# Extending the one-hot matmul lookup from four to eight embedding fields, with later table loads and a changed SBUF layout

A Trainium2 kernel in raw Bass, reviewed for correctness before it was run.

## The reference

~~~python
import numpy as np
import jax
import jax.numpy as jnp
def _softmax(x, axis=-1):
    return jax.nn.softmax(x, axis=axis)
def _gelu(x):
    return jax.nn.gelu(x, approximate=True)
def _silu(x):
    return jax.nn.silu(x)
def _sigmoid(x):
    return jax.nn.sigmoid(x)
def _layernorm(x, axis=-1, eps=1e-05):
    m = jnp.mean(x, axis=axis, keepdims=True)
    v = jnp.var(x, axis=axis, keepdims=True)
    return (x - m) / jnp.sqrt(v + eps)
def _scatter_add(tgt, idx, src, axis=0):
    return tgt.at[idx].add(src)
def _segment_sum(src, seg, n):
    return jax.ops.segment_sum(src, seg, n)
kernel_name = 'mk_dlrm_tower_d1_rec_r8_516cde'
def setup_inputs(seed: int=0):
    np.random.seed(seed)
    _w = jnp.asarray
    def _rec_inputs():
        import jax
        import jax.numpy as jnp
        _tk = jax.random.key(seed)
        dense_ctx = jax.random.normal(jax.random.fold_in(_tk, 190), (512, 16), jnp.float32)
        ids = jnp.stack([jax.random.randint(jax.random.fold_in(_tk, 200 + f), (512,), 0, v, jnp.int32) for f, v in enumerate([1000, 1000, 1250, 1000, 1000, 125000, 12500, 1000, 12500, 125000, 125000, 12500, 1000, 1000, 1250, 1250, 12500, 1000, 12500, 12500, 1250, 1000, 1000, 1000, 12500, 1250, 1000, 1250, 1000, 1000, 1000, 1000, 1000, 1000, 1250, 1250, 1000, 1000, 12500, 1000])], axis=1)
        tbl_0 = 0.05 * jax.random.normal(jax.random.fold_in(_tk, 500 + 0), (1000, 64), jnp.float32)
        tbl_1 = 0.05 * jax.random.normal(jax.random.fold_in(_tk, 500 + 1), (1000, 64), jnp.float32)
        tbl_2 = 0.05 * jax.random.normal(jax.random.fold_in(_tk, 500 + 2), (1250, 64), jnp.float32)
        tbl_3 = 0.05 * jax.random.normal(jax.random.fold_in(_tk, 500 + 3), (1000, 64), jnp.float32)
        tbl_4 = 0.05 * jax.random.normal(jax.random.fold_in(_tk, 500 + 4), (1000, 64), jnp.float32)
        tbl_5 = 0.05 * jax.random.normal(jax.random.fold_in(_tk, 500 + 5), (125000, 64), jnp.float32)
        tbl_6 = 0.05 * jax.random.normal(jax.random.fold_in(_tk, 500 + 6), (12500, 64), jnp.float32)
        tbl_7 = 0.05 * jax.random.normal(jax.random.fold_in(_tk, 500 + 7), (1000, 64), jnp.float32)
        tbl_8 = 0.05 * jax.random.normal(jax.random.fold_in(_tk, 500 + 8), (12500, 64), jnp.float32)
        tbl_9 = 0.05 * jax.random.normal(jax.random.fold_in(_tk, 500 + 9), (125000, 64), jnp.float32)
        tbl_10 = 0.05 * jax.random.normal(jax.random.fold_in(_tk, 500 + 10), (125000, 64), jnp.float32)
        tbl_11 = 0.05 * jax.random.normal(jax.random.fold_in(_tk, 500 + 11), (12500, 64), jnp.float32)
        tbl_12 = 0.05 * jax.random.normal(jax.random.fold_in(_tk, 500 + 12), (1000, 64), jnp.float32)
        tbl_13 = 0.05 * jax.random.normal(jax.random.fold_in(_tk, 500 + 13), (1000, 64), jnp.float32)
        tbl_14 = 0.05 * jax.random.normal(jax.random.fold_in(_tk, 500 + 14), (1250, 64), jnp.float32)
        tbl_15 = 0.05 * jax.random.normal(jax.random.fold_in(_tk, 500 + 15), (1250, 64), jnp.float32)
        tbl_16 = 0.05 * jax.random.normal(jax.random.fold_in(_tk, 500 + 16), (12500, 64), jnp.float32)
        tbl_17 = 0.05 * jax.random.normal(jax.random.fold_in(_tk, 500 + 17), (1000, 64), jnp.float32)
        tbl_18 = 0.05 * jax.random.normal(jax.random.fold_in(_tk, 500 + 18), (12500, 64), jnp.float32)
        tbl_19 = 0.05 * jax.random.normal(jax.random.fold_in(_tk, 500 + 19), (12500, 64), jnp.float32)
        tbl_20 = 0.05 * jax.random.normal(jax.random.fold_in(_tk, 500 + 20), (1250, 64), jnp.float32)
        tbl_21 = 0.05 * jax.random.normal(jax.random.fold_in(_tk, 500 + 21), (1000, 64), jnp.float32)
        tbl_22 = 0.05 * jax.random.normal(jax.random.fold_in(_tk, 500 + 22), (1000, 64), jnp.float32)
        tbl_23 = 0.05 * jax.random.normal(jax.random.fold_in(_tk, 500 + 23), (1000, 64), jnp.float32)
        tbl_24 = 0.05 * jax.random.normal(jax.random.fold_in(_tk, 500 + 24), (12500, 64), jnp.float32)
        tbl_25 = 0.05 * jax.random.normal(jax.random.fold_in(_tk, 500 + 25), (1250, 64), jnp.float32)
        tbl_26 = 0.05 * jax.random.normal(jax.random.fold_in(_tk, 500 + 26), (1000, 64), jnp.float32)
        tbl_27 = 0.05 * jax.random.normal(jax.random.fold_in(_tk, 500 + 27), (1250, 64), jnp.float32)
        tbl_28 = 0.05 * jax.random.normal(jax.random.fold_in(_tk, 500 + 28), (1000, 64), jnp.float32)
        tbl_29 = 0.05 * jax.random.normal(jax.random.fold_in(_tk, 500 + 29), (1000, 64), jnp.float32)
        tbl_30 = 0.05 * jax.random.normal(jax.random.fold_in(_tk, 500 + 30), (1000, 64), jnp.float32)
        tbl_31 = 0.05 * jax.random.normal(jax.random.fold_in(_tk, 500 + 31), (1000, 64), jnp.float32)
        tbl_32 = 0.05 * jax.random.normal(jax.random.fold_in(_tk, 500 + 32), (1000, 64), jnp.float32)
        tbl_33 = 0.05 * jax.random.normal(jax.random.fold_in(_tk, 500 + 33), (1000, 64), jnp.float32)
        tbl_34 = 0.05 * jax.random.normal(jax.random.fold_in(_tk, 500 + 34), (1250, 64), jnp.float32)
        tbl_35 = 0.05 * jax.random.normal(jax.random.fold_in(_tk, 500 + 35), (1250, 64), jnp.float32)
        tbl_36 = 0.05 * jax.random.normal(jax.random.fold_in(_tk, 500 + 36), (1000, 64), jnp.float32)
        tbl_37 = 0.05 * jax.random.normal(jax.random.fold_in(_tk, 500 + 37), (1000, 64), jnp.float32)
        tbl_38 = 0.05 * jax.random.normal(jax.random.fold_in(_tk, 500 + 38), (12500, 64), jnp.float32)
        tbl_39 = 0.05 * jax.random.normal(jax.random.fold_in(_tk, 500 + 39), (1000, 64), jnp.float32)
        _rk = jax.random.fold_in(_tk, 7)
        W_top1 = 0.0354441 * jax.random.normal(jax.random.fold_in(_tk, 801), (796, 512), jnp.float32)
        W_top2 = 0.0441942 * jax.random.normal(jax.random.fold_in(_tk, 802), (512, 256), jnp.float32)
        W_top3 = 0.0625 * jax.random.normal(jax.random.fold_in(_tk, 803), (256, 1), jnp.float32)
        b_top1 = jnp.zeros((512,), jnp.float32)
        b_top2 = jnp.zeros((256,), jnp.float32)
        return (dense_ctx, ids, tbl_0, tbl_1, tbl_2, tbl_3, tbl_4, tbl_5, tbl_6, tbl_7, tbl_8, tbl_9, tbl_10, tbl_11, tbl_12, tbl_13, tbl_14, tbl_15, tbl_16, tbl_17, tbl_18, tbl_19, tbl_20, tbl_21, tbl_22, tbl_23, tbl_24, tbl_25, tbl_26, tbl_27, tbl_28, tbl_29, tbl_30, tbl_31, tbl_32, tbl_33, tbl_34, tbl_35, tbl_36, tbl_37, tbl_38, tbl_39, W_top1, b_top1, W_top2, b_top2, W_top3)
    dense_ctx, ids, tbl_0, tbl_1, tbl_2, tbl_3, tbl_4, tbl_5, tbl_6, tbl_7, tbl_8, tbl_9, tbl_10, tbl_11, tbl_12, tbl_13, tbl_14, tbl_15, tbl_16, tbl_17, tbl_18, tbl_19, tbl_20, tbl_21, tbl_22, tbl_23, tbl_24, tbl_25, tbl_26, tbl_27, tbl_28, tbl_29, tbl_30, tbl_31, tbl_32, tbl_33, tbl_34, tbl_35, tbl_36, tbl_37, tbl_38, tbl_39, W_top1, b_top1, W_top2, b_top2, W_top3 = _rec_inputs()
    def _L0_rec_setup():
        import jax, jax.numpy as jnp
        import numpy as np
        def _pair_indices(num_fields):
            i_idx, j_idx = np.triu_indices(num_fields, k=1)
            return (jnp.asarray(i_idx), jnp.asarray(j_idx))
        key = jax.random.key(seed)
        k1, k2 = jax.random.split(key)
        B, F, D = (256, 40, 64)
        P = F * (F - 1) // 2
        x = jax.random.normal(k1, (B, F, D), dtype=jnp.float32)
        W = jax.random.normal(k2, (P, D, D), dtype=jnp.float32) * (1.0 / np.sqrt(D))
        return {'x': x, 'W': W}
    _L0_rec_all = _L0_rec_setup()
    _L0_rec_in = {k: v for k, v in _L0_rec_all.items() if k in ('W',)}
    del _L0_rec_all
    return {'dense_ctx': dense_ctx, 'ids': ids, 'tbl_0': tbl_0, 'tbl_1': tbl_1, 'tbl_2': tbl_2, 'tbl_3': tbl_3, 'tbl_4': tbl_4, 'tbl_5': tbl_5, 'tbl_6': tbl_6, 'tbl_7': tbl_7, 'tbl_8': tbl_8, 'tbl_9': tbl_9, 'tbl_10': tbl_10, 'tbl_11': tbl_11, 'tbl_12': tbl_12, 'tbl_13': tbl_13, 'tbl_14': tbl_14, 'tbl_15': tbl_15, 'tbl_16': tbl_16, 'tbl_17': tbl_17, 'tbl_18': tbl_18, 'tbl_19': tbl_19, 'tbl_20': tbl_20, 'tbl_21': tbl_21, 'tbl_22': tbl_22, 'tbl_23': tbl_23, 'tbl_24': tbl_24, 'tbl_25': tbl_25, 'tbl_26': tbl_26, 'tbl_27': tbl_27, 'tbl_28': tbl_28, 'tbl_29': tbl_29, 'tbl_30': tbl_30, 'tbl_31': tbl_31, 'tbl_32': tbl_32, 'tbl_33': tbl_33, 'tbl_34': tbl_34, 'tbl_35': tbl_35, 'tbl_36': tbl_36, 'tbl_37': tbl_37, 'tbl_38': tbl_38, 'tbl_39': tbl_39, 'W_top1': W_top1, 'b_top1': b_top1, 'W_top2': W_top2, 'b_top2': b_top2, 'W_top3': W_top3, 'L0_rec_W': _L0_rec_in['W']}
def reference(dense_ctx, ids, tbl_0, tbl_1, tbl_2, tbl_3, tbl_4, tbl_5, tbl_6, tbl_7, tbl_8, tbl_9, tbl_10, tbl_11, tbl_12, tbl_13, tbl_14, tbl_15, tbl_16, tbl_17, tbl_18, tbl_19, tbl_20, tbl_21, tbl_22, tbl_23, tbl_24, tbl_25, tbl_26, tbl_27, tbl_28, tbl_29, tbl_30, tbl_31, tbl_32, tbl_33, tbl_34, tbl_35, tbl_36, tbl_37, tbl_38, tbl_39, W_top1, b_top1, W_top2, b_top2, W_top3, L0_rec_W):
    import jax
    import jax.numpy as jnp
    def _L0_rec_ref(x, W):
        import jax, jax.numpy as jnp
        import numpy as np
        def _pair_indices(num_fields):
            i_idx, j_idx = np.triu_indices(num_fields, k=1)
            return (jnp.asarray(i_idx), jnp.asarray(j_idx))
        B, F, D = x.shape
        i_idx, j_idx = _pair_indices(F)
        vi = x[:, i_idx, :]
        vj = x[:, j_idx, :]
        viW = jnp.einsum('bpd,pde->bpe', vi, W)
        out = jnp.einsum('bpe,bpe->bp', viW, vj)
        return out
    e = jnp.stack([tbl_0[ids[:, 0]], tbl_1[ids[:, 1]], tbl_2[ids[:, 2]], tbl_3[ids[:, 3]], tbl_4[ids[:, 4]], tbl_5[ids[:, 5]], tbl_6[ids[:, 6]], tbl_7[ids[:, 7]], tbl_8[ids[:, 8]], tbl_9[ids[:, 9]], tbl_10[ids[:, 10]], tbl_11[ids[:, 11]], tbl_12[ids[:, 12]], tbl_13[ids[:, 13]], tbl_14[ids[:, 14]], tbl_15[ids[:, 15]], tbl_16[ids[:, 16]], tbl_17[ids[:, 17]], tbl_18[ids[:, 18]], tbl_19[ids[:, 19]], tbl_20[ids[:, 20]], tbl_21[ids[:, 21]], tbl_22[ids[:, 22]], tbl_23[ids[:, 23]], tbl_24[ids[:, 24]], tbl_25[ids[:, 25]], tbl_26[ids[:, 26]], tbl_27[ids[:, 27]], tbl_28[ids[:, 28]], tbl_29[ids[:, 29]], tbl_30[ids[:, 30]], tbl_31[ids[:, 31]], tbl_32[ids[:, 32]], tbl_33[ids[:, 33]], tbl_34[ids[:, 34]], tbl_35[ids[:, 35]], tbl_36[ids[:, 36]], tbl_37[ids[:, 37]], tbl_38[ids[:, 38]], tbl_39[ids[:, 39]]], axis=1)
    z = _L0_rec_ref(e, L0_rec_W)
    z = z.reshape(z.shape[0], -1)
    h = jnp.concatenate([z, dense_ctx], axis=1)
    h = jnp.maximum(h @ W_top1 + b_top1, 0.0)
    h = jnp.maximum(h @ W_top2 + b_top2, 0.0)
    y = h @ W_top3
    return y
_drawn_inputs = setup_inputs
def setup_inputs(seed=0):
    import zlib
    import numpy as np
    out = dict(_drawn_inputs(seed))
    spreads = {'b_top1': (0.0, 0.1), 'b_top2': (0.0, 0.1)}
    factors = {}
    for name, (base, spread) in spreads.items():
        noise = np.random.default_rng([zlib.crc32(name.encode()), seed]).standard_normal(out[name].shape)
        drawn = base * np.exp(spread * noise) if base else spread * noise
        out[name] = jnp.asarray(drawn.astype(out[name].dtype))
    for name, factor in factors.items():
        out[name] = (out[name] * factor).astype(out[name].dtype)
    return out
~~~

## The kernel before

This version passed the check below.

~~~python
from contextlib import ExitStack
import numpy as np
import concourse.bass as bass
from concourse import mybir
ALU = mybir.AluOpType
ACT = mybir.ActivationFunctionType
F32 = mybir.dt.float32
F32R = mybir.dt.float32r
I32 = mybir.dt.int32
P = 128
B = 512
BT = B // P
F = 40
D = 64
NP = F // 2
N_DENSE = 16
N1, N2 = 512, 256
M1, M2 = N1 // P, N2 // P
ONE_HOT_PAIRS = (0, 2)
ONE_HOT_FIELDS = (0, 1, 3, 4)
TABLE_ROWS = 1000
TK = 8
CHUNK = 8
W_SLOTS = 6
Y_SLOTS = 3
G_UNITS = 12
ROW_SLOTS = 6
ROUND = 4
BANK_ROUNDS = 8
SUM_LAG = 3
MIX_SLOTS = 2
LEADS = {2: 0, 3: 1, 4: 1, 5: 1, 6: 2}
LEAD = 3
PARTIAL_PAIRS = 2
PARTIAL_EVERY = 6
SPACER = 128
def plan_order():
    one_hot, others = list(ONE_HOT_FIELDS), [f for f in range(F) if f not in ONE_HOT_FIELDS]
    return [(one_hot if p // 2 in ONE_HOT_PAIRS else others).pop(0) for p in range(F)]
ORDER = plan_order()
GATHERED = [k for k in range(NP) if k not in ONE_HOT_PAIRS]
LOOKED_UP = [2 * k + h for k in ONE_HOT_PAIRS for h in range(2)]
def plan_units():
    units, first = [], {}
    for k in range(1, NP):
        first[k] = len(units)
        cross = [("cross", m, k) for m in range(k)]
        if k % 4 == 3:
            cross.insert(min(k, 6), ("inner", k // 4))
        units += cross
    return units, first
UNITS, FIRST = plan_units()
STEPS = len(UNITS)
CHUNKS = -(-STEPS // CHUNK)
ROUNDS = -(-STEPS // ROUND)
BANKS = -(-ROUNDS // BANK_ROUNDS)
LAST_UNITS = STEPS - ROUND * BANK_ROUNDS * (BANKS - 1)
assert LAST_UNITS <= ROUND and STEPS == 195
FIRST_LATE = 2 * PARTIAL_PAIRS
DENSE_ROW = 4
INNER_AT = {u[1]: s for s, u in enumerate(UNITS) if u[0] == "inner"}
def pairs_of(s):
    unit = UNITS[s]
    if unit[0] == "cross":
        _, m, k = unit
        return [(h, h, hh, 2 * m + h, 2 * k + hh) for h in range(2) for hh in range(2)]
    a = 4 * unit[1]
    return [(1 - n % 2, n // 2, n % 2, 2 * (a + n) + 1 - n % 2, 2 * (a + n) + n % 2) for n in range(4)]
def w_columns(s, bank, half):
    at = bank if UNITS[s][0] == "inner" else half
    return slice(D * at, D * at + D)
def z_row(s, bank, half):
    r = s // ROUND
    return r // BANK_ROUNDS, 32 * (s % ROUND) + 4 * (r % BANK_ROUNDS) + 2 * bank + half
def plan_jobs():
    jobs_at = [[] for _ in range(STEPS)]
    jobs_at[0] = [("look", 0), ("look", 1), ("turn", 1)]
    for k in range(2, NP):
        at = FIRST[k] - LEADS.get(k, LEAD)
        jobs_at[at] += [("look", 2 * k), ("look", 2 * k + 1)] if k in ONE_HOT_PAIRS else [("turn", k)]
    for q, s in INNER_AT.items():
        jobs_at[max(FIRST[4 * q + 3], s - 4)].append(("mix", q))
    for pair in range(PARTIAL_PAIRS):
        start = ROUND * BANK_ROUNDS * 2 * (pair + 1) + SUM_LAG + 4
        for m in range(M1):
            jobs_at[start + PARTIAL_EVERY * m].append(("partial", pair, m))
    return jobs_at
JOBS_AT = plan_jobs()
JOBS = [job for at in JOBS_AT for job in at]
TURNS = [job for job in JOBS if job[0] in ("look", "turn", "partial")]
TURN_SEQ = {job: n for n, job in enumerate(TURNS)}
EARLY_TURNS = sum(job[0] != "mix" for job in JOBS_AT[0])
TURN_BANK = [2 * Y_SLOTS - n if n < EARLY_TURNS else 2 * Y_SLOTS for n in range(len(TURNS))]
ON_DVE = [job[0] == "look" or (job[0] == "partial" and job[1] > 0) for job in TURNS]
LOOKS = [job[1] for job in TURNS if job[0] == "look"]
assert LOOKS == LOOKED_UP
def round_at(s):
    r, rest = divmod(s - SUM_LAG - (ROUND - 1), ROUND)
    return r if rest == 0 and r >= 0 else None
def dlrm_tower(nc, ids, ids_one_hot, row_numbers, small_tables, tables, dense_t, w_units, w1, b1, w2, b2, w3, out):
    ctx = ExitStack()
    with ctx:
        def sb(name, shape, dt=F32):
            return ctx.enter_context(nc.sbuf_tensor(name, shape, dt))
        def ps(name, shape):
            return ctx.enter_context(nc.psum_tensor(name, shape, F32))
        def sem(name):
            return ctx.enter_context(nc.semaphore(name))
        ids_sb = sb("ids_sb", [P, BT, F], I32)
        ident = sb("ident", [P, P])
        selector = sb("selector", [P, 62])
        rows = sb("rows", [P, ROW_SLOTS, BT, 2 * D])
        x = sb("x", [P, NP, B])
        numbers = sb("numbers", [P, TK])
        ids_all = sb("ids_all", [P, 2, B], I32)
        table = sb("table", [P, 2, TK * D])
        table_parts = sb("table_parts", [P, 2, TK, 2 * D], F32R)
        w_sb = sb("w_sb", [P, W_SLOTS, CHUNK * P])
        prod = sb("prod", [P, 2 * G_UNITS, B])
        z_sb = sb("z_sb", [P, BANKS, B])
        w3_sb = sb("w3_sb", [P, M2])
        b1_sb = sb("b1_sb", [P, M1])
        b2_sb = sb("b2_sb", [P, M2])
        spacer = sb("spacer", [P, SPACER])
        with nc.sbuf_tensor("one_hot", [P, 2, TK, B], F32R) as one_hot:
            pass
        w1_sb = sb("w1_sb", [P, BANKS, N1])
        w2_sb = sb("w2_sb", [P, M1, N2])
        partial_sb = sb("partial_sb", [P, M1 - 1, B])
        x_mix = sb("x_mix", [P, MIX_SLOTS, 2, B])
        partial = [partial_sb[:, m, :] for m in range(M1 - 1)] + [z_sb[:, 0, :]]
        h1_sb = prod[:, 0:M1, :]
        h2_sb = prod[:, M1:M1 + M2, :]
        y_sb = prod[0:1, M1 + M2, :]
        y_ps = ps("y_ps", [P, Y_SLOTS, 2, B])
        z_ps = ps("z_ps", [P, B])
        t_ps = ps("t_ps", [P, B])[:]
        def turn_ps(n):
            bank = TURN_BANK[n]
            return t_ps if bank == 2 * Y_SLOTS else y_ps[:, bank // 2, bank % 2, :]
        h1_ps = [y_ps[:, m // 2, m % 2, :] for m in range(M1)]
        h2_ps = [y_ps[:, 2, m, :] for m in range(M2)]
        out_ps = t_ps[0:1, :]
        ids_loaded = sem("ids_loaded")
        gathered = [sem(f"gathered{s}") for s in range(ROW_SLOTS)]
        w_loaded = [sem(f"w_loaded{s}") for s in range(W_SLOTS)]
        table_loaded = [sem(f"table_loaded{s}") for s in range(2)]
        numbers_loaded = sem("numbers_loaded")
        w1_loaded = sem("w1_loaded")
        mlp_loaded = sem("mlp_loaded")
        dense_loaded = sem("dense_loaded")
        ident_zeroed = sem("ident_zeroed")
        ident_ready = sem("ident_ready")
        spaced = sem("spaced")
        selector_zeroed = sem("selector_zeroed")
        selector_ready = sem("selector_ready")
        z_zeroed = sem("z_zeroed")
        table_high = sem("table_high")
        one_hot_made = sem("one_hot_made")
        turned = sem("turned")
        high_copied = sem("high_copied")
        turn_on_act = sem("turn_on_act")
        turn_on_dve = sem("turn_on_dve")
        mixed = sem("mixed")
        y_ready = sem("y_ready")
        prod_ready = sem("prod_ready")
        round_summed = sem("round_summed")
        z_saved = sem("z_saved")
        h1_summed = sem("h1_summed")
        h1_added = sem("h1_added")
        h1_ready = sem("h1_ready")
        h2_summed = sem("h2_summed")
        h2_ready = sem("h2_ready")
        out_summed = sem("out_summed")
        out_ready = sem("out_ready")
        out_stored = sem("out_stored")
        def wait_turn_done(eng, n):
            if ON_DVE[n]:
                eng.wait_ge(turn_on_dve, sum(ON_DVE[:n + 1]))
            else:
                eng.wait_ge(turn_on_act, n + 1 - sum(ON_DVE[:n + 1]))
        def wait_x(eng, k):
            if k in ONE_HOT_PAIRS:
                wait_turn_done(eng, TURN_SEQ["look", 2 * k + 1])
            else:
                wait_turn_done(eng, TURN_SEQ["turn", k])
        block = ctx.enter_context(nc.Block())
        @block.sync
        def _(sp):
            def load_weights(c):
                if c >= W_SLOTS:
                    sp.wait_ge(y_ready, CHUNK * (c - W_SLOTS + 1))
                sp.dma_start(w_sb[:, c % W_SLOTS, :], w_units[c]).then_inc(w_loaded[c % W_SLOTS], 16)
            def load_table(n):
                if n >= 2:
                    sp.wait_ge(one_hot_made, 2 * (n - 1))
                sp.dma_start(ids_all[:, n % 2, :],
                             ids_one_hot[n:n + 1, :].to_broadcast([P, B])).then_inc(table_loaded[n % 2], 16)
                sp.dma_start(table[:, n % 2, :], small_tables[n]).then_inc(table_loaded[n % 2], 16)
            sp.dma_start(ids_sb[:], ids.rearrange("(t p) f -> p t f", p=P)).then_inc(ids_loaded, 16)
            sp.dma_start(numbers[:], row_numbers).then_inc(numbers_loaded, 16)
            load_table(0)
            load_table(1)
            load_weights(0)
            load_table(2)
            load_table(3)
            for c in range(1, CHUNKS):
                load_weights(c)
                if c == 5:
                    sp.wait_ge(z_zeroed, 1)
                    sp.dma_start(z_sb[DENSE_ROW:DENSE_ROW + N_DENSE, BANKS - 1, :],
                                 dense_t).then_inc(dense_loaded, 16)
                if c == 6:
                    sp.dma_start(w1_sb[:], w1).then_inc(w1_loaded, 16)
                if c == 8:
                    sp.dma_start(w2_sb[:], w2).then_inc(mlp_loaded, 16)
                    sp.dma_start(w3_sb[:], w3).then_inc(mlp_loaded, 16)
                    sp.dma_start(b1_sb[:], b1).then_inc(mlp_loaded, 16)
                    sp.dma_start(b2_sb[:], b2).then_inc(mlp_loaded, 16)
            sp.wait_ge(out_ready, 1)
            sp.dma_start(out.rearrange("b o -> o b"), y_sb).then_inc(out_stored, 16)
            sp.wait_ge(out_stored, 16)
        @block.gpsimd
        def _(pool):
            pool.memset(ident[:], 0.0).then_inc(ident_zeroed, 1)
            pool.wait_ge(ident_zeroed, 1)
            pool.affine_select(out=ident[:], in_=ident[:], compare_op=ALU.not_equal, fill=1.0, base=0,
                               pattern=[[-1, P]], channel_multiplier=1).then_inc(ident_ready, 1)
            pool.wait_ge(ids_loaded, 16)
            for n, k in enumerate(GATHERED):
                if n >= ROW_SLOTS:
                    pool.wait_ge(turned, TURN_SEQ["turn", GATHERED[n - ROW_SLOTS]] + 1)
                for h in range(2):
                    f = ORDER[2 * k + h]
                    for bt in range(BT):
                        if (at := 2 * BT * n + BT * h + bt) > 0:
                            pool.memset(spacer[:], 0.0).then_inc(spaced, 1)
                            pool.wait_ge(spaced, at)
                        pool.indirect_dma_start(
                            rows[:, n % ROW_SLOTS, bt, h * D:(h + 1) * D], None, tables[f],
                            bass.IndirectOffsetOnAxis(ap=ids_sb[:, bt, f:f + 1], axis=0),
                        ).then_inc(gathered[n % ROW_SLOTS], 16)
        @block.scalar
        def _(act):
            def high_table(n):
                act.wait_ge(table_loaded[n % 2], 32 * (n // 2 + 1))
                if n >= 2:
                    act.wait_ge(turned, TURN_SEQ["look", LOOKS[n - 2]] + 1)
                own = D * (n % 2)
                act.activation(table_parts[:, n % 2, :, own:own + D],
                               table[:, n % 2, :].rearrange("p (k d) -> p k d", d=D),
                               ACT.Copy).then_inc(table_high, 1)
            def copy_turn(job):
                n = TURN_SEQ[job]
                if job[0] == "partial" and job[1]:
                    return
                act.wait_ge(turned, n + 1)
                if job[0] == "look":
                    k, h = divmod(job[1], 2)
                    own = slice(D * h, D * h + D)
                    act.activation(x[own, k, :], turn_ps(n)[own, :], ACT.Copy).then_inc(high_copied, 1)
                elif job[0] == "turn":
                    act.activation(x[:, job[1], :], turn_ps(n), ACT.Copy).then_inc(turn_on_act, 1)
                else:
                    act.activation(partial[job[2]], turn_ps(n), ACT.Copy).then_inc(turn_on_act, 1)
            def mix(q):
                if q >= MIX_SLOTS:
                    act.wait_ge(prod_ready, INNER_AT[q - MIX_SLOTS] + 1)
                for n in range(4):
                    k, own = 4 * q + n, slice(D * (n % 2), D * (n % 2) + D)
                    wait_x(act, k)
                    act.activation(x_mix[own, q % MIX_SLOTS, n // 2, :], x[own, k, :],
                                   ACT.Copy).then_inc(mixed, 1)
            def save_bank(r):
                act.wait_ge(round_summed, r + 1)
                act.activation(z_sb[:, r // BANK_ROUNDS, :], z_ps[:], ACT.Copy).then_inc(z_saved, 1)
            high_table(0)
            high_table(1)
            for s in range(STEPS):
                for job in JOBS_AT[s]:
                    if job[0] == "mix":
                        mix(job[1])
                    else:
                        copy_turn(job)
                        if job[0] == "look" and LOOKS.index(job[1]) + 2 < len(LOOKS):
                            high_table(LOOKS.index(job[1]) + 2)
                if (r := round_at(s)) is not None and r % BANK_ROUNDS == BANK_ROUNDS - 1:
                    save_bank(r)
            for r in range(BANK_ROUNDS - 1, ROUNDS, BANK_ROUNDS):
                if ROUND * r + ROUND - 1 + SUM_LAG >= STEPS:
                    save_bank(r)
            act.wait_ge(round_summed, ROUNDS)
            act.wait_ge(dense_loaded, 16)
            for c in range(LAST_UNITS):
                act.activation(z_sb[32 * c:32 * c + 4, BANKS - 1, :], z_ps[32 * c:32 * c + 4, :],
                               ACT.Copy).then_inc(z_saved, 1)
            act.wait_ge(mlp_loaded, 64)
            for m in range(M1):
                act.wait_ge(h1_added, m + 1)
                act.activation(h1_sb[:, m, :], partial[m], ACT.Relu, bias=b1_sb[:, m:m + 1]).then_inc(h1_ready, 1)
            for m in range(M2):
                act.wait_ge(h2_summed, m + 1)
                act.activation(h2_sb[:, m, :], h2_ps[m], ACT.Relu, bias=b2_sb[:, m:m + 1]).then_inc(h2_ready, 1)
            act.wait_ge(out_summed, 1)
            act.activation(y_sb, out_ps, ACT.Copy).then_inc(out_ready, 1)
        @block.vector
        def _(dve):
            dve.memset(selector[:], 0.0).then_inc(selector_zeroed, 1)
            dve.memset(z_sb[:, BANKS - 1, :], 0.0).then_inc(z_zeroed, 1)
            dve.wait_ge(selector_zeroed, 1)
            for n in range(2):
                dve.memset(selector[D * n:D * n + D, 30 + n:31 + n], 1.0).then_inc(selector_ready, 1)
            def compare_ids(n):
                own, other = D * (n % 2), D * (1 - n % 2)
                dve.wait_ge(table_high, n + 1)
                dve.tensor_tensor(table_parts[:, n % 2, :, other:other + D],
                                  table[:, n % 2, :].rearrange("p (k d) -> p k d", d=D),
                                  table_parts[:, n % 2, :, own:own + D].bitcast(F32), ALU.subtract)
                if n == 0:
                    dve.wait_ge(numbers_loaded, 16)
                for k in range(TK):
                    ins = dve.tensor_scalar(one_hot[:, n % 2, k, :], ids_all[:, n % 2, :],
                                            numbers[:, k:k + 1], None, ALU.is_equal)
                    if k % (TK // 2) == TK // 2 - 1:
                        ins.then_inc(one_hot_made, 1)
            def fold(p):
                k, h = divmod(p, 2)
                own, other = slice(D * h, D * h + D), slice(D - D * h, P - D * h)
                dve.wait_ge(high_copied, LOOKS.index(p) + 1)
                dve.tensor_tensor(x[own, k, :], turn_ps(TURN_SEQ["look", p])[other, :], x[own, k, :],
                                  ALU.add).then_inc(turn_on_dve, 1)
            def add_partial(job):
                n = TURN_SEQ[job]
                dve.wait_ge(turned, n + 1)
                dve.tensor_tensor(partial[job[2]], turn_ps(n), partial[job[2]], ALU.add).then_inc(turn_on_dve, 1)
            def multiply(s):
                if s >= G_UNITS:
                    dve.wait_ge(round_summed, (s - G_UNITS) // ROUND + 1)
                unit = UNITS[s]
                if unit[0] == "cross":
                    if unit[1] == 0:
                        wait_x(dve, unit[2])
                    leaf = x[:, unit[2]:unit[2] + 1, :].to_broadcast([P, 2, B])
                else:
                    dve.wait_ge(mixed, 4 * unit[1] + 4)
                    leaf = x_mix[:, unit[1] % MIX_SLOTS, :, :]
                at = 2 * (s % G_UNITS)
                dve.wait_ge(y_ready, s + 1)
                dve.tensor_tensor(prod[:, at:at + 2, :], y_ps[:, s % Y_SLOTS], leaf, ALU.mult).then_inc(prod_ready, 1)
            compare_ids(0)
            compare_ids(1)
            for s in range(STEPS):
                for job in JOBS_AT[s]:
                    if job[0] == "look":
                        fold(job[1])
                        if LOOKS.index(job[1]) + 2 < len(LOOKS):
                            compare_ids(LOOKS.index(job[1]) + 2)
                    elif job[0] == "partial" and job[1]:
                        add_partial(job)
                multiply(s)
            for m in range(M1):
                dve.wait_ge(h1_summed, m + 1)
                dve.tensor_tensor(partial[m], h1_ps[m], partial[m], ALU.add).then_inc(h1_added, 1)
        @block.tensor
        def _(pe):
            def look_up(p, dst):
                n = LOOKS.index(p)
                for k in range(TK):
                    if k % (TK // 2) == 0:
                        pe.wait_ge(one_hot_made, 2 * n + 1 + k // (TK // 2))
                    ins = pe.matmul(dst, table_parts[:, n % 2, k, :], one_hot[:, n % 2, k, :],
                                    start=(k == 0), stop=(k == TK - 1))
                ins.then_inc(turned, 1)
            def turn(job):
                n = TURN_SEQ[job]
                dst = turn_ps(n)
                if TURN_BANK[n] in TURN_BANK[:n]:
                    wait_turn_done(pe, max(i for i in range(n) if TURN_BANK[i] == TURN_BANK[n]))
                if job[0] == "look":
                    look_up(job[1], dst)
                elif job[0] == "turn":
                    at = GATHERED.index(job[1])
                    pe.wait_ge(gathered[at % ROW_SLOTS], 16 * 2 * BT * (at // ROW_SLOTS + 1))
                    for bt in range(BT):
                        ins = pe.transpose(dst[:, P * bt:P * bt + P], rows[:, at % ROW_SLOTS, bt, :], ident[:])
                    ins.then_inc(turned, 1)
                else:
                    _, pair, m = job
                    if m == 0:
                        if pair == 0:
                            pe.wait_ge(w1_loaded, 16)
                        pe.wait_ge(z_saved, 2 * pair + 2)
                    for b in (2 * pair, 2 * pair + 1):
                        ins = pe.matmul(dst, w1_sb[:, b, P * m:P * m + P], z_sb[:, b, :],
                                        start=(b % 2 == 0), stop=(b % 2 == 1))
                    ins.then_inc(turned, 1)
            def multiply(s):
                unit, c = UNITS[s], s // CHUNK
                if s % CHUNK == 0:
                    pe.wait_ge(w_loaded[c % W_SLOTS], 16 * (c // W_SLOTS + 1))
                if s >= Y_SLOTS:
                    pe.wait_ge(prod_ready, s - Y_SLOTS + 1)
                elif any(bank // 2 == s for bank in TURN_BANK[:EARLY_TURNS]):
                    wait_turn_done(pe, max(n for n in range(EARLY_TURNS) if TURN_BANK[n] // 2 == s))
                at, slot = P * (s % CHUNK), s % Y_SLOTS
                low, high = slice(0, D), slice(D, P)
                if unit[0] == "cross":
                    _, m, k = unit
                    if m == 0:
                        wait_x(pe, k)
                    if k == 1:
                        wait_x(pe, 0)
                    for h, own in enumerate((low, high)):
                        ins = pe.matmul(y_ps[:, slot, h, :], w_sb[own, c % W_SLOTS, at:at + P], x[own, m, :],
                                        start=True, stop=True)
                    ins.then_inc(y_ready, 1)
                    return
                for own, into, first in ((low, high, 1), (high, low, 0)):
                    for bank in range(2):
                        k = 4 * unit[1] + 2 * bank + first
                        ins = pe.matmul(y_ps[into, slot, bank, :],
                                        w_sb[own, c % W_SLOTS, at + D * bank:at + D * bank + D], x[own, k, :],
                                        start=True, stop=True)
                ins.then_inc(y_ready, 1)
            def sum_round(r):
                units = range(ROUND * r, min(ROUND * r + ROUND, STEPS))
                pe.wait_ge(prod_ready, units[-1] + 1)
                if r == 0:
                    pe.wait_ge(selector_ready, 2)
                elif r % BANK_ROUNDS == 0:
                    pe.wait_ge(z_saved, r // BANK_ROUNDS)
                row = 4 * (r % BANK_ROUNDS)
                for n in range(2):
                    for u in units:
                        last = n == 1 and (r % BANK_ROUNDS == BANK_ROUNDS - 1 or u + ROUND >= STEPS)
                        q = 32 * (u % ROUND)
                        ins = pe.matmul(z_ps[q:q + 32, :], selector[:, 30 - row - 2 * n:62 - row - 2 * n],
                                        prod[:, 2 * (u % G_UNITS) + n, :],
                                        start=(n == 0 and row == 0), stop=last)
                ins.then_inc(round_summed, 1)
            def first_layer(b, m):
                if m == 0:
                    pe.wait_ge(z_saved, b + 1 if b < BANKS - 1 else b + LAST_UNITS)
                return pe.matmul(h1_ps[m], w1_sb[:, b, P * m:P * m + P], z_sb[:, b, :],
                                 start=(b == FIRST_LATE), stop=(b == BANKS - 1))
            pe.wait_ge(ident_ready, 1)
            for s in range(STEPS):
                for job in JOBS_AT[s]:
                    if job[0] != "mix":
                        turn(job)
                multiply(s)
                if (r := round_at(s)) is not None:
                    sum_round(r)
            for r in range(ROUNDS - 1):
                if ROUND * r + ROUND - 1 + SUM_LAG >= STEPS:
                    sum_round(r)
            assert STEPS % Y_SLOTS == 0
            pe.wait_ge(prod_ready, STEPS - 2)
            for m in range(2):
                first_layer(FIRST_LATE, m)
            sum_round(ROUNDS - 1)
            pe.wait_ge(prod_ready, STEPS)
            for b in range(FIRST_LATE, BANKS):
                for m in range(2 if b == FIRST_LATE else 0, M1):
                    ins = first_layer(b, m)
                    if b == BANKS - 1:
                        ins.then_inc(h1_summed, 1)
            pe.wait_ge(mlp_loaded, 64)
            for k in range(M1):
                pe.wait_ge(h1_ready, k + 1)
                for m in range(M2):
                    ins = pe.matmul(h2_ps[m], w2_sb[:, k, P * m:P * m + P], h1_sb[:, k, :],
                                    start=(k == 0), stop=(k == M1 - 1))
                    if k == M1 - 1:
                        ins.then_inc(h2_summed, 1)
            for k in range(M2):
                pe.wait_ge(h2_ready, k + 1)
                ins = pe.matmul(out_ps, w3_sb[:, k:k + 1], h2_sb[:, k, :], start=(k == 0), stop=(k == M2 - 1))
            ins.then_inc(out_summed, 1)
def pair_numbers():
    return {p: n for n, p in enumerate(zip(*np.triu_indices(F, k=1)))}
def lay_out_units(w):
    number = pair_numbers()
    laid = np.zeros((CHUNKS, P, CHUNK, P), w.dtype)
    for s in range(STEPS):
        for rows, bank, half, i, j in pairs_of(s):
            i, j = ORDER[i], ORDER[j]
            m = w[number[(i, j)]] if i < j else w[number[(j, i)]].T
            laid[s // CHUNK, D * rows:D * rows + D, s % CHUNK, w_columns(s, bank, half)] = m
    return laid.reshape(CHUNKS, P, CHUNK * P)
def lay_out_top1(w):
    number = pair_numbers()
    laid = np.zeros((P, BANKS, N1), w.dtype)
    for s in range(STEPS):
        for _, bank, half, i, j in pairs_of(s):
            z_bank, row = z_row(s, bank, half)
            i, j = ORDER[i], ORDER[j]
            laid[row, z_bank] = w[number[(min(i, j), max(i, j))]]
    laid[DENSE_ROW:DENSE_ROW + N_DENSE, BANKS - 1] = w[len(number):]
    return laid
def lay_out_table(t):
    laid = np.zeros((P * TK, D), t.dtype)
    laid[:TABLE_ROWS] = t
    return laid.reshape(P, TK * D)
def kernel(**inputs):
    import concourse.bacc as _bacc
    from concourse.bass_utils import run_bass_kernel_spmd as _run
    a = {name: np.ascontiguousarray(x) for name, x in inputs.items()}
    gathered = [f for f in range(F) if f not in ONE_HOT_FIELDS]
    arrays = {
        "in_ids": a["ids"],
        "in_ids_one_hot": np.ascontiguousarray(a["ids"][:, ONE_HOT_FIELDS].T),
        "in_row_numbers": np.arange(P * TK, dtype=np.float32).reshape(P, TK),
        "in_small_tables": np.stack([lay_out_table(a[f"tbl_{f}"]) for f in ONE_HOT_FIELDS]),
        **{f"in_tbl_{f}": a[f"tbl_{f}"] for f in gathered},
        "in_dense_t": np.ascontiguousarray(a["dense_ctx"].T),
        "in_w_units": lay_out_units(a["L0_rec_W"]),
        "in_w1": lay_out_top1(a["W_top1"]),
        "in_b1": np.ascontiguousarray(a["b_top1"].reshape(M1, P).T),
        "in_w2": np.ascontiguousarray(a["W_top2"].reshape(M1, P, N2).transpose(1, 0, 2)),
        "in_b2": np.ascontiguousarray(a["b_top2"].reshape(M2, P).T),
        "in_w3": np.ascontiguousarray(a["W_top3"].reshape(M2, P).T),
    }
    nc = _bacc.Bacc("TRN2", target_bir_lowering=False, num_devices=1)
    ap = {name: nc.dram_tensor(name, x.shape, mybir.dt.from_np(x.dtype), kind="ExternalInput").ap()
          for name, x in arrays.items()}
    out = nc.dram_tensor("out_y", (B, 1), F32, kind="ExternalOutput").ap()
    dlrm_tower(nc, ap["in_ids"], ap["in_ids_one_hot"], ap["in_row_numbers"], ap["in_small_tables"],
               {f: ap[f"in_tbl_{f}"] for f in gathered}, ap["in_dense_t"], ap["in_w_units"],
               ap["in_w1"], ap["in_b1"], ap["in_w2"], ap["in_b2"], ap["in_w3"], out)
    r = _run(nc, [arrays], core_ids=[0])
    return r.results[0]["out_y"]
~~~

## The change

The change moves four more 1000-row fields (7, 12, 13, 17) off the indirect gather and onto the one-hot matmul path, as pairs 4 and 6. This spares GpSimd sixteen `indirect_dma_start` calls. Tables 4 to 7 are streamed through the same two table slots, interleaved with the weight chunks on the sync queue. `x_mix` gets SBUF of its own, because one-hot work now continues while the inner units are being mixed.

~~~diff
--- before.py
+++ after.py
@@ -15,10 +15,10 @@
 NP = F // 2
 N_DENSE = 16
 N1, N2 = 512, 256
 M1, M2 = N1 // P, N2 // P
-ONE_HOT_PAIRS = (0, 2)
-ONE_HOT_FIELDS = (0, 1, 3, 4)
+ONE_HOT_PAIRS = (0, 2, 4, 6)
+ONE_HOT_FIELDS = (0, 1, 3, 4, 7, 12, 13, 17)
 TABLE_ROWS = 1000
 TK = 8
 CHUNK = 8
 W_SLOTS = 6
@@ -120,15 +120,15 @@
         z_sb = sb("z_sb", [P, BANKS, B])
         w3_sb = sb("w3_sb", [P, M2])
         b1_sb = sb("b1_sb", [P, M1])
         b2_sb = sb("b2_sb", [P, M2])
+        x_mix = sb("x_mix", [P, MIX_SLOTS, 2, B])
         spacer = sb("spacer", [P, SPACER])
         with nc.sbuf_tensor("one_hot", [P, 2, TK, B], F32R) as one_hot:
             pass
         w1_sb = sb("w1_sb", [P, BANKS, N1])
         w2_sb = sb("w2_sb", [P, M1, N2])
         partial_sb = sb("partial_sb", [P, M1 - 1, B])
-        x_mix = sb("x_mix", [P, MIX_SLOTS, 2, B])
         partial = [partial_sb[:, m, :] for m in range(M1 - 1)] + [z_sb[:, 0, :]]
         h1_sb = prod[:, 0:M1, :]
         h2_sb = prod[:, M1:M1 + M2, :]
         y_sb = prod[0:1, M1 + M2, :]
@@ -205,8 +205,10 @@
             load_table(2)
             load_table(3)
             for c in range(1, CHUNKS):
                 load_weights(c)
+                for n in range(2 * c + 2, min(2 * c + 4, len(LOOKS))):
+                    load_table(n)
                 if c == 5:
                     sp.wait_ge(z_zeroed, 1)
                     sp.dma_start(z_sb[DENSE_ROW:DENSE_ROW + N_DENSE, BANKS - 1, :],
                                  dense_t).then_inc(dense_loaded, 16)
~~~

## The check

The check is the build for the chip, then a run in the instruction-level simulator with its race detector on. The run must end, and the outputs must be finite and agree with the reference within bounds. The ways it can end:

A. it passes
B. a data race: two accesses to the same memory (SBUF, PSUM or DRAM) that nothing orders, a PSUM bank conflict among them
C. a semaphore race: a wait that different increments can meet, or an increment or clear that is not ordered with a wait and can change what the wait sees
D. deadlock or hang: instructions wait on each other for ever, whether the build finds the cycle, the simulator stops, or the run times out
E. NaN or inf turns up in an output or on the way
F. wrong values: finite, but they differ from the reference by more than the check allows
G. a read of memory that was never written or still holds another tile's data, or an access out of bounds
H. the build refuses the kernel: no space, an operand or instruction that the hardware rules do not allow, or a check of the builder such as low-precision accumulation
I. the chip stops the program with an error

## The review, before the run

**Schedule.** `FIRST` is 1, 3, 7, 11, 16, 22 for k = 2 to 7. With `LEADS`, looks 0 and 1 fall at step 0, looks 4 and 5 at step 1, looks 8 and 9 at step 6, and looks 12 and 13 at step 14. `LOOKS` is [0, 1, 4, 5, 8, 9, 12, 13]. It equals `LOOKED_UP`, and list position and half have the same parity, so `own` and `other` stay right. Before the change the last lookup was at step 1.

**Table slots.** `load_table(n)` waits for `one_hot_made` at `2 * (n - 1)`, which is the end of `compare_ids(n - 2)`. Loads 4 to 7 wait for 6, 8, 10 and 12. Compares 2 to 5 provide these counts on DVE in steps 0 and 1. `table_loaded` reaches 32 per load, and both DMAs of a slot land before its next load can start. Safe.

**Deadlock.** Sync blocks on loads 4 to 7 after chunks 0 and 1 have been issued. Steps 0 to 15 need only those chunks, and the compares it waits for run in steps 0 and 1. ACT's `high_table(6)` follows the copy of look 8, and DVE's `compare_ids(6)` follows fold(8). No cycle.

**`table_parts` and `one_hot` slots among the compares.** `high_table(n)` waits for `turned` of look n-2. `compare_ids(n)` comes after the fold of look n-2. Safe.

**PSUM.** Later turns share `t_ps`, and each waits for the previous turn through `wait_turn_done`. Fold waits for `high_copied`. Unchanged and safe.

**Space.** The buffers come to about 200,632 bytes per partition, counting `x_mix` at 8,192 and `one_hot` at 32,768. The Trainium skill's SBUF page puts usable space on trn2 at about 208 KiB (212,992 bytes). It fits.

**Data layout.** All eight fields have 1000 rows. `plan_order`, `lay_out_units` and `lay_out_top1` all use `ORDER`. Consistent.

**`x_mix`.** It no longer overlays `one_hot`. `mix(0)` at step 3 would otherwise have written into slot 1 during later lookups. Safe now.

**The remaining overlay deserves the least trust.** `one_hot` is allocated and released by `with nc.sbuf_tensor("one_hot", ...) as one_hot: pass`. `w1_sb`, `w2_sb` and `partial_sb` then take the same bytes. `w1_sb` is 7 × 512 × 4 = 14,336 bytes. One `one_hot` slot is 8 × 512 × 4 = 16,384 bytes, so `w1_sb` covers k = 0 to 6 of slot 0.

The sync engine issues `sp.dma_start(w1_sb[:], w1)` at `c == 6`. Its only relevant guard is the wait in `load_weights(6)`: `y_ready` ≥ 8 × (6 - 6 + 1) = 8, the end of unit 7. That was late enough when the last lookup ran at step 1.

Now look 12 (n = 6, slot 0) runs on PE at step 14 and reads `one_hot[:, 0, k, :]`. `compare_ids(6)` fills that slot at DVE step 6. PE's `wait_x` for pair 4 at step 7 waits for fold(9), which follows that compare, so the compare's writes precede the DMA. Nothing makes the DMA wait for look 12's matmuls. PE has six more units to run before them, so the DMA can land first and replace one-hot columns by weights. The DMA write and the PE reads are unordered on the same SBUF bytes.

Look 13 uses slot 1, which begins at byte 16,384, beyond `w1_sb`. `w2_sb` is loaded at `c == 8` after `y_ready` ≥ 24, which is past step 14. The partials come at step 71 and later. Only the `w1_sb` load is too early. On a chip the same fault could give wrong embeddings for pair 6.

A wait before the `w1` load for `turned` to cover look 13, or moving that load to `c == 7` (`y_ready` ≥ 16), would close it.

Chances: A 4%, B 87%, C 1%, D 1%, E 1%, F 3%, G 1%, H 2%, I 0%.

Forecast: B.

## The result

The version failed with a data race.

~~~text
RaceCondition: Single-core race (core 0)
READ(one_hot) without proper synchronization with prior op WRITE(w1_sb) that updates w1_loaded to 16, but this READ only waited on w1_loaded >= 0. The prior op is SDMA packets on HWDGE queue of SP (qSPDynamicHW) engines 0,1,2,3,4,5,6,7,8,9,10,11,12,13,14,15 (#26 on engine 0).
Prior Instruction I-86 :  SP DMACopy out=[dt.float32@w1_sb_set:[[3584, 128], [1, 3584]]] in=[dt.float32@in_w1_set:[[3584, 128], [1, 3584]]] queue=qSPDynamicHW mode=Copy oob_is_err=True cce_op=AluOpType.bypass single_packet=False ant_dge_precooked=True  update:S[w1_loaded]+=16
Current Instruction I-1813 :  PE Matmult wait:S[one_hot_made]>=13 out=[dt.float32@t_ps_set:[[512, 128], [1, 512]]] in=[dt.float32r@one_hot_set:[[8192, 128], [1, 512]], dt.float32r@table_parts_set:[[2048, 128], [1, 128]]] start_tensor_calc=True stop_tensor_calc=False tile_size=(128, 128) tile_position=(0, 0) 
~~~

## The repair

A later version passed the same check. Against the failing version:

~~~diff
--- before.py
+++ after.py
@@ -212,9 +212,9 @@
                     sp.wait_ge(z_zeroed, 1)
                     sp.dma_start(z_sb[DENSE_ROW:DENSE_ROW + N_DENSE, BANKS - 1, :],
                                  dense_t).then_inc(dense_loaded, 16)
-                if c == 6:
+                if c == 9:
                     sp.dma_start(w1_sb[:], w1).then_inc(w1_loaded, 16)
-                if c == 8:
+                if c == 11:
                     sp.dma_start(w2_sb[:], w2).then_inc(mlp_loaded, 16)
                     sp.dma_start(w3_sb[:], w3).then_inc(mlp_loaded, 16)
                     sp.dma_start(b1_sb[:], b1).then_inc(mlp_loaded, 16)
~~~

## Why

**The fault.** `one_hot` is allocated and released at once by `with nc.sbuf_tensor("one_hot", [P, 2, TK, B], F32R) as one_hot:` followed by `pass`. `w1_sb`, `w2_sb` and `partial_sb` are allocated next and take the same bytes. Each has to be written only after the last lookup that reads the bytes beneath it. The change moved the last lookups later and left the load of `w1_sb` where it was.

**The sizes.** `w1_sb` holds 7 × 512 fp32 words, or 14,336 bytes per partition. The tool shows the same 3584 elements. One `one_hot` slot is 8 × 512 × 4 = 16,384 bytes. If `w1_sb` starts where `one_hot` did, it covers k = 0 to 6 of slot 0.

**The order.**
- `FIRST[6]` is 16 and `LEADS[6]` is 2, so looks 12 and 13 run at step 14. Before the change, the last lookups ran at step 1.
- Look 12 is number 6 in `LOOKS`, so it reads slot 0. Its k = 0 matmul waits for `one_hot_made` at 2 × 6 + 1 + 0 = 13. That is the tool's `wait:S[one_hot_made]>=13`, with `start_tensor_calc=True`.
- The sync engine issues `sp.dma_start(w1_sb[:], w1)` at `c == 6`, behind `sp.wait_ge(y_ready, CHUNK * (c - W_SLOTS + 1))`. With c = 6 that is 8, reached by unit 7.
- Units 8 to 13 still lie between unit 7 and look 12.

Nothing orders the DMA against look 12. The report names the DMA as the prior operation and the matmul as the current one, so the detector met the write first in this run.

**What the message invites.** It says the read "only waited on w1_loaded >= 0". Making look 12 wait for `w1_loaded` would order the two, but the matmul would then read weights. The write has to follow the read.

**The repair.** `if c == 9:` puts the `w1_sb` load after `load_weights(9)`, which waits for `y_ready` at 8 × (9 - 6 + 1) = 32. Unit 16 is the first that needs pair 6. Its `wait_x` on PE waits for `fold(13)`, which follows looks 12 and 13. A count of 32 therefore comes after both lookups. This is a real ordering, so it cures the fault. The first use of `w1_sb`, the partial at step 71, still has its own wait on `w1_loaded`.

The move of the `w2_sb`, `w3_sb`, `b1_sb` and `b2_sb` loads from `c == 8` to `c == 11` is not needed by this arithmetic. The old place already waited for `y_ready` at 24, past step 14. `w3_sb` and the biases do not share bytes with `one_hot`. No run shows the first move alone.

In the failing change, the new home for `x_mix` and the `load_table` calls play no part in this race; the late lookups come from pairs 4 and 6 in `ONE_HOT_PAIRS`.

**Not settled.** The printed message shows one race and gives no addresses. Whether this run's outputs would have been wrong is not shown. A load at `c == 7` (`y_ready` at 16) would follow look 13 by PE program order alone; look 12 also lies behind the wait of look 13's turn for `fold(12)`, since both turns use `t_ps` (not run).

## On a chip

Yes, when the DMA lands first: parts of look 12's one-hot matrix would then hold `W_top1` weights, giving wrong embeddings for field 13 with no error from the code. The Trainium skill's architecture overview calls unsynchronised concurrent access to the same memory a real hazard. No chip run is shown, and whether the DMA would win there depends on timing.

## The review in hindsight

The review was right on letter, place and mechanism. The deciding step was to compare the new step of the last lookup, 14, with the guard of the old load, "`y_ready` ≥ 8 × (6 - 6 + 1) = 8, the end of unit 7", instead of taking the overlay as settled because the earlier version passed.

It also separated the write side from the read side. Pair 4's `wait_x` at step 7 orders the writes of `compare_ids(6)` before the DMA, which leaves only look 12's reads. The tool then named exactly that read, at `one_hot_made` 13. The statement "Only the `w1_sb` load is too early" agrees with the arithmetic for the repair's second move.

One proposed fix, `c == 7`, is tighter than the repair. It rests on look 13's `t_ps` wait for `fold(12)` and on PE program order, where the repair's count lies beyond `wait_x` for pair 6; it was not run.

## What to carry to other kernels

When a change makes a buffer live longer, list every buffer laid over its bytes and recompute the guard of each one's first write, even where those lines are untouched. A guard that is only a progress count, such as `y_ready` at 8, protects an overlay only while the last reader falls before that count. When a detector reports a read after an unordered write, decide which of the two should come first before adding a wait, because the wait its wording suggests may order them the wrong way round.
